# A change to a kernel

A Trainium2 kernel in Tile for eight cores. Each change is traced through the code before it is run; then its result is given, and at the end why.

## The inputs

From the reference program:

~~~python
kernel_name = 'mk_vit_tower_postln_d1_tok_img512_r4_fbab72'
~~~

The reference program's inputs, by name, type and shape, before any split over the cores:

~~~text
x: bfloat16 [64, 84, 84, 3]
L0_tok_conv_w: bfloat16 [16, 16, 15, 128]
L0_tok_conv_b: bfloat16 [128]
L0_tok_gamma: bfloat16 [128]
L0_tok_beta: bfloat16 [128]
L0_tok_dense_w: bfloat16 [128, 128]
L0_tok_dense_b: bfloat16 [128]
L0_attn_K1_w: bfloat16 [128, 128]
L0_attn_K1_b: bfloat16 [128]
L0_attn_Q1_w: bfloat16 [128, 128]
L0_attn_K2_w: bfloat16 [128, 128]
L0_attn_K2_b: bfloat16 [128]
L0_attn_Q2_w: bfloat16 [128, 128]
L0_attn_V_w: bfloat16 [128, 128]
L0_attn_lambda_q1: bfloat16 [8, 1]
L0_attn_lambda_k1: bfloat16 [8, 1]
L0_attn_lambda_q2: bfloat16 [8, 1]
L0_attn_lambda_k2: bfloat16 [8, 1]
L0_attn_gn_w: bfloat16 [128]
L0_attn_gn_b: bfloat16 [128]
L0_attn_out_w: bfloat16 [128, 128]
L0_attn_out_b: bfloat16 [128]
L0_ffn_gfc1_w: bfloat16 [128, 128]
L0_ffn_gfc1_b: bfloat16 [128]
L0_ffn_gfc2_w: bfloat16 [8, 128]
L0_ffn_gfc2_b: bfloat16 [8]
L0_ffn_W1: bfloat16 [512, 128]
L0_ffn_b1: bfloat16 [512]
L0_ffn_W2: bfloat16 [128, 512]
L0_ffn_b2: bfloat16 [128]
L0_ffn_ln_g: bfloat16 [128]
L0_ffn_ln_b: bfloat16 [128]
L0_ffn_tv_W1: bfloat16 [8, 512, 128]
L0_ffn_tv_b1: bfloat16 [8, 512]
L0_ffn_tv_W2: bfloat16 [8, 128, 512]
L0_ffn_tv_b2: bfloat16 [8, 128]
L0_ffn_tv_ln_g: bfloat16 [8, 128]
L0_ffn_tv_ln_b: bfloat16 [8, 128]
~~~

## The kernel

This version passes the check below. Lines that stand in the diff are not repeated here, as marked.

~~~python
import concourse.bass as bass
from concourse import mybir
from concourse.libnrt import PhysicalAddress
from concourse.replica_groups import logical_to_physical_core_id
from concourse.kernels.custom_comms.operand import get_peer_info
BF = mybir.dt.bfloat16
F32 = mybir.dt.float32
ACT = mybir.ActivationFunctionType
ALU = mybir.AluOpType
AX = mybir.AxisListType
def input_shard_spec():
    c8 = ("core_a", "core_b", "hbm")
    return {"x": (c8, None, None, None), "L0_ffn_tv_W1": (c8, None, None), "L0_ffn_tv_W2": (c8, None, None)}
def _t(h):
    return h[tuple(slice(None) for _ in h.shape)]
def _d(h, offset, dims):
    return bass.AP(_t(h).tensor, offset, [list(d) for d in dims])
def kernel(tc, ins, outs):
    nc = tc.nc
    I = lambda n: ins[n]
    out = outs[0]
    with tc.sbuf_pool(name="sb", bufs=1) as sb, tc.psum_pool(name="ps", bufs=1) as ps:
        ncnt = [0]
        def S(shape, dt, name):
            return sb.tile(shape, dt, name=name)
        def PB(bank, shape, dt, name):
            ncnt[0] += 1
            return ps.tile(shape, dt, name=f"{name}_{ncnt[0]}", offset=2048 * bank)
        nc.scalar.preload_act_table_set("natural_log_exp_and_others")
        xt = S([40, 5 + 18 * 252], BF, "xt")
        nc.vector.memset(xt[0:8, 0:257], 0.0)
        onesq = S([128, 512], BF, "onesq")
        nc.vector.memset(onesq[:], 1.0)
        wc = S([128, 2, 5, 384], BF, "wc")
        nc.sync.dma_start(out=xt[8:40, 2:4541], in_=_d(I("x"), 15 * 252 - 3, [[4032, 4], [21168, 8], [1, 4539]]))
        nc.sync.dma_start(out=xt[0:8, 257:4541], in_=_d(I("x"), 0, [[21168, 8], [1, 4284]]))
        for h in range(2):
            nc.sync.dma_start(
                out=wc[:, h, :, :],
                in_=_d(I("L0_tok_conv_w"), h * 128 * 1920, [[1920, 128], [1, 1920]]),
            )
        xq = S([40, 2, 18, 54], BF, "xq")
        xqc = S([40, 3 * 972 + 64], BF, "xqc")
        nc.vector.memset(xqc[:, 2916:2980], 0.0)
        wrm = PB(7, [128, 512], F32, "wrm")
        for i in range(8):
            nc.tensor.matmul(wrm[:], onesq[:, 0:128], onesq[:], start=True, stop=True)
        ident = S([128, 128], BF, "ident")
        nc.gpsimd.memset(ident[:], 1.0)
        nc.gpsimd.affine_select(out=ident[:], in_=ident[:], compare_op=ALU.is_equal, fill=0.0, base=0,
                                pattern=[[-1, 128]], channel_multiplier=1)
        PBASE = 56
        pm = S([128, 336], BF, "pm")
        nc.vector.memset(pm[:], 0.0)
        nc.vector.tensor_copy(
            pm[:, PBASE:PBASE + 144].rearrange("p (a b) -> p a b", a=8)[:, :, 0:16],
            ident[:].rearrange("p (a b) -> p a b", a=8),
        )
        vec = S([8, 128], BF, "vec")
        for i, n in enumerate(["L0_tok_dense_b", "L0_attn_out_b", "L0_tok_conv_b", "L0_tok_gamma", "L0_tok_beta",
                               "L0_attn_gn_w", "L0_attn_gn_b", "L0_ffn_gfc1_b"]):
            nc.gpsimd.dma_start(out=vec[i:i + 1, :], in_=_d(I(n), 0, [[128, 1], [1, 128]]))
        wn = S([128, 8, 128], BF, "wn")
        wnames = ["L0_attn_Q1_w", "L0_attn_Q2_w", "L0_attn_K1_w", "L0_attn_K2_w", "L0_attn_V_w", "L0_attn_out_w", "L0_ffn_gfc1_w"]
        dw = S([128, 128], BF, "dw")
        nc.sync.dma_start(out=dw[:], in_=_t(I("L0_tok_dense_w")))
        for i, n in enumerate(wnames):
            nc.sync.dma_start(out=wn[:, i, :], in_=_t(I(n)))
        nc.sync.dma_start(out=wn[0:8, 7, :], in_=_t(I("L0_ffn_gfc2_w")))
        w1n = S([128, 2, 4, 128], BF, "w1n")
        w2n = S([128, 2, 512], BF, "w2n")
        nc.sync.dma_start(out=w1n[:, 0, :, :], in_=_d(I("L0_ffn_tv_W1"), 0, [[512, 128], [1, 512]]))
        nc.sync.dma_start(out=w2n[:, 0, :], in_=_d(I("L0_ffn_tv_W2"), 0, [[512, 128], [1, 512]]))
        nc.sync.dma_start(out=w1n[:, 1, :, :], in_=_d(I("L0_ffn_W1"), 0, [[512, 128], [1, 512]]))
# ... lines 75 to 84 stand in the diff
        tvb1 = S([8, 512], BF, "tvb1")
        tvb2 = S([9, 128], BF, "tvb2")
        b1r = S([1, 512], BF, "b1r")
# ... lines 88 to 94 stand in the diff
        nc.sync.dma_start(out=b1r[:], in_=_d(I("L0_ffn_b1"), 0, [[512, 1], [1, 512]]))
        nc.sync.dma_start(out=tvb2[0:8, :], in_=_t(I("L0_ffn_tv_b2")))
# ... lines 97 to 107 stand in the diff
        nc.gpsimd.memset(qt[:], 0.0)
# ... lines 109 to 125 stand in the diff
            nc.gpsimd.memset(gmat[32 * g:32 * g + 32, 32 * g:32 * g + 32], 1.0 / 800.0)
# ... lines 127 to 132 stand in the diff
            if j == 0:
                nc.vector.memset(xq[:, 0, :, 0:3], 0.0)
        for j in (3, 4, 2):
            d_ = xqc[:, (j - 2) * 972:(j - 1) * 972].rearrange("p (c r x) -> p c r x", c=3, r=18)
            s_ = bass.AP(xt[:].tensor, 2 + 48 * j, [[xb, 40], [1, 3], [252, 18], [3, 18]])
            if j == 2:
                nc.vector.tensor_copy(d_, s_)
            else:
                nc.scalar.activation(d_, s_, ACT.Copy)
        xk = S([126, 3, 3, 200], BF, "xk")
        xkf = xk[:].rearrange("p g c t -> p (g c) t")
        xp = PB(0, [128, 2, 1024], BF, "xp")
        GR = [7, 7, 4]
        def xtr(j, t):
            g, c = divmod(t, 3)
            n = GR[g]
            m = 18 * n
            if j < 2:
                src = bass.AP(xq[:].tensor, j * 972 + g * 378 + c, [[xq[:].ap[0][0], 40], [3, m]])
            else:
                m = 128
                src = xqc[:, (j - 2) * 972 + c * 324 + g * 126:(j - 2) * 972 + c * 324 + g * 126 + 128]
            bk, tt = (0, t) if t < 5 else (1, t - 5)
            nc.tensor.transpose(xp[0:m, bk, tt * 200 + j * 40:tt * 200 + j * 40 + 40], src, ident[0:40, 0:40])
        we = S([128, 3, 384], BF, "we")
        SH = [(0, 0), (0, -1), (0, 1), (-1, 0), (1, 0)]
        fp = [PB(4 + g, [128, 384], F32, "fp") for g in range(3)]
        M = [128, 128, 72]
        folds = [(hf, g, i) for hf, g in [(0, 0), (0, 1), (1, 1), (1, 2)] for i in range(5)]
        def fold(hf, g, i):
            a, b = SH[i]
            off = PBASE + (7 * g - 8 * hf - 1 - a) * 18 - 1 - b
            nc.tensor.matmul(fp[g][0:M[g], :], pm[:, off:off + M[g]],
                             bass.AP(wc[:].tensor, hf * 1920 + i * 384, [[wc[:].ap[0][0], 128], [1, 384]]),
                             start=(i == 0 and (hf == 0 or g == 2)), stop=(i == 4 and (hf == 1 or g == 0)))
        for j in (0, 1, 3, 2, 4):
            for t in range(9):
                xtr(j, t)
        for f in folds:
            fold(*f)
        nc.vector.tensor_copy(xkf[:, 0:5, :], xp[0:126, 0, 0:1000].rearrange("p (t c) -> p t c", t=5))
        nc.scalar.activation(xkf[:, 5:6, :], xp[0:126, 1, 0:200].rearrange("p (t c) -> p t c", t=1), ACT.Copy)
        nc.scalar.activation(we[:, 0, :], fp[0][:], ACT.Copy)
        nc.scalar.activation(xkf[0:72, 6:9, :], xp[0:72, 1, 200:800].rearrange("p (t c) -> p t c", t=3), ACT.Copy)
# ... lines 177 to 225 stand in the diff
            K = [126, 126, 72][g]
            nc.tensor.matmul(yp[:], we[0:K, g, c * 128:c * 128 + 128], xk[0:K, g, c, :], start=(t == 0), stop=(t == 8))
# ... lines 228 to 235 stand in the diff
        nc.scalar.activation(sq[:], yc[:], ACT.Square)
        vp = PB(5, [128, 200], F32, "vp")
        nc.tensor.matmul(vp[:], onesq[:, 0:128], sq[:], start=True, stop=True)
        rs1 = S([128, 200], F32, "rs1")
        nc.scalar.activation(rs1[:], vp[:], ACT.Ln, bias=epst[:, 0:1], scale=1.0 / 128.0)
# ... lines 241 to 249 stand in the diff
        for u, dst in enumerate([wown, wbase]):
            tpw = PB(u, [128, 8, 128], BF, "tw")
            for ft in range(4):
                nc.tensor.transpose(tpw[:, ft, :], w1n[:, u, ft, :], ident[:])
                nc.tensor.transpose(tpw[:, 4 + ft, :], w2n[:, u, :].rearrange("p (f t) -> p t f", t=4)[:, ft, :], ident[:])
            if u == 0:
                nc.vector.tensor_copy(dst[:], tpw[:])
            else:
                nc.scalar.activation(dst[:, 0:4], tpw[:, 0:4], ACT.Copy)
                nc.scalar.activation(dst[:, 4:8], tpw[:, 4:8], ACT.Copy)
        with tc.collective(replica_groups=[list(range(8))], shared_outs=[wall[:]], sems=1) as cc:
            (recv,) = cc.sems
# ... lines 262 to 481 stand in the diff
~~~

## The check

Each version is built for the chip and then run in the instruction-level simulator with its race detector on. The run must end, and the outputs must be finite and agree with the reference within bounds. A version can fail by a data race, a semaphore race, a deadlock, NaN or inf, wrong values, a read of memory that it has not written, or a refusal by the build. The simulator fills memory that was never written with NaN and refuses most reads of bytes that still belong to an earlier tile. Tile gives a tile its slot at its first write; tiles of one tag take their slots in the order in which the code first writes them, while other ready work may be reordered; a deadlock over slots is found when the kernel is built.

## Change 1, to the kernel above

~~~diff
--- before.py
+++ after.py
@@ -75,10 +75,9 @@
         nc.sync.dma_start(out=w2n[:, 1, :], in_=_t(I("L0_ffn_W2")))
         cen = S([128, 128], BF, "cen")
         nc.gpsimd.tensor_scalar_add(cen[:], ident[:], -1.0 / 128.0)
-        kbrow = S([1, 2, 8, 2, 16], BF, "kbrow")
-        nc.gpsimd.memset(kbrow[:], 0.0)
+        kbrow = S([1, 8, 2, 16], BF, "kbrow")
         for m, n in enumerate(["L0_attn_K1_b", "L0_attn_K2_b"]):
-            nc.gpsimd.dma_start(out=kbrow[:, m, :, m, :], in_=_d(I(n), 0, [[128, 1], [16, 8], [1, 16]]))
+            nc.gpsimd.dma_start(out=kbrow[:, :, m, :], in_=_d(I(n), 0, [[128, 1], [16, 8], [1, 16]]))
         lamr = S([1, 4, 8], BF, "lamr")
         for i, n in enumerate(["L0_attn_lambda_q1", "L0_attn_lambda_q2", "L0_attn_lambda_k1", "L0_attn_lambda_k2"]):
             nc.gpsimd.dma_start(out=lamr[:, i, :], in_=_d(I(n), 0, [[8, 1], [1, 8]]))
@@ -88,7 +87,6 @@
         gb2c = S([8, 1], BF, "gb2c")
         gb2r = S([1, 8], BF, "gb2r")
         lnt = S([9, 2, 128], BF, "lnt")
-        lnr = S([1, 2, 128], BF, "lnr")
         nc.gpsimd.dma_start(out=gb2r[:], in_=_d(I("L0_ffn_gfc2_b"), 0, [[8, 1], [1, 8]]))
         nc.gpsimd.dma_start(out=gb2c[:], in_=_d(I("L0_ffn_gfc2_b"), 0, [[1, 8], [1, 1]]))
         nc.sync.dma_start(out=tvb1[:], in_=_t(I("L0_ffn_tv_b1")))
@@ -97,11 +95,12 @@
         nc.sync.dma_start(out=tvb2[8:9, :], in_=_d(I("L0_ffn_b2"), 0, [[128, 1], [1, 128]]))
         for i, (a, b) in enumerate([("L0_ffn_tv_ln_g", "L0_ffn_ln_g"), ("L0_ffn_tv_ln_b", "L0_ffn_ln_b")]):
             nc.sync.dma_start(out=lnt[0:8, i, :], in_=_t(I(a)))
-            nc.sync.dma_start(out=lnr[:, i, :], in_=_d(I(b), 0, [[128, 1], [1, 128]]))
             nc.sync.dma_start(out=lnt[8:9, i, :], in_=_d(I(b), 0, [[128, 1], [1, 128]]))
-        wq = S([128, 8, 2, 16], BF, "wq")
-        wk = S([128, 2, 8, 2, 16], BF, "wk")
-        nc.gpsimd.memset(wk[:], 0.0)
+        mrow = S([1, 2, 8, 2, 8], BF, "mrow")
+        nc.gpsimd.memset(mrow[:], 0.0)
+        mv_ = mrow[:].rearrange("p m a b c -> p m (a b c)").rearrange("p m (a t d) -> p m a t d", a=4, t=2)
+        for m in range(2):
+            nc.gpsimd.memset(mv_[:, m, :, m, :], 1.0)
         zt = S([128, 8, 32], BF, "zt")
         nc.gpsimd.memset(zt[:], 0.0)
         qt = S([128, 2, 8, 32], BF, "qt")
@@ -109,17 +108,13 @@
         kbd = S([128, 2, 8, 2, 25], BF, "kbd")
         vbd = S([128, 8, 2, 4, 16], BF, "vbd")
         nc.gpsimd.memset(vbd[:], 0.0)
-        at = [S([128, 2, 4, 32], BF, f"at{T}") for T in range(2)]
+        at = [S([128, 2, 2, 4, 32], BF, f"at{T}") for T in range(2)]
         for T in range(2):
             nc.gpsimd.memset(at[T][:], 0.0)
-        gx = S([9, 2, 25, 4], BF, "gx")
-        nc.gpsimd.memset(gx[:], 1.0)
-        coef = S([9, 100], BF, "coef")
-        nc.gpsimd.memset(coef[:], 1.0)
-        nc.gpsimd.affine_select(out=coef[:], in_=coef[:], compare_op=ALU.is_ge, fill=-8.0, base=7,
-                                pattern=[[0, 100]], channel_multiplier=-1)
-        onef = S([1, 128], F32, "onef")
-        nc.gpsimd.memset(onef[:], 1.0)
+        hones = S([128, 64], BF, "hones")
+        nc.gpsimd.memset(hones[:], 0.0)
+        for a in range(4):
+            nc.gpsimd.memset(hones[32 * a:32 * a + 32, 16 * a:16 * a + 16], 1.0)
         gmat = S([128, 128], F32, "gmat")
         nc.gpsimd.memset(gmat[:], 0.0)
         for g in range(4):
@@ -127,6 +122,16 @@
         epst = S([128, 2], F32, "epst")
         nc.vector.memset(epst[:, 0:1], 1e-3)
         nc.vector.memset(epst[:, 1:2], 1e-5)
+        gx = S([9, 2, 25, 4], BF, "gx")
+        nc.gpsimd.memset(gx[:], 1.0)
+        coef = S([9, 100], F32, "coef")
+        nc.gpsimd.memset(coef[:], 0.03)
+        nc.gpsimd.affine_select(out=coef[:], in_=coef[:], compare_op=ALU.is_ge, fill=1.0 - 8 * 0.03, base=7,
+                                pattern=[[0, 100]], channel_multiplier=-1)
+        lnf = S([9, 2, 128], F32, "lnf")
+        nc.gpsimd.tensor_copy(lnf[:], lnt[:])
+        onef = S([1, 128], F32, "onef")
+        nc.gpsimd.memset(onef[:], 1.0)
         xb = xt[:].ap[0][0]
         for j in range(2):
             nc.vector.tensor_copy(xq[:, j], bass.AP(xt[:].tensor, 2 + 48 * j, [[xb, 40], [252, 18], [1, 54]]))
@@ -177,49 +182,81 @@
         nc.vector.tensor_copy(we[:, 1, :], fp[1][:])
         nc.scalar.activation(we[0:72, 2, :], fp[2][0:72, :], ACT.Copy)
         cp = PB(3, [128, 512], F32, "cp")
+        wp = PB(2, [128, 8, 128], BF, "wp")
+        for i in range(5):
+            nc.tensor.transpose(wp[:, i, :], wn[:, i, :], ident[:])
+        wqk = S([128, 2, 8, 2, 16], BF, "wqk")
+        for u in range(2):
+            nc.vector.tensor_copy(wqk[:, u].rearrange("p h m d -> p m h d"), wp[:, 2 * u:2 * u + 2, :].rearrange("p m (h d) -> p m h d", h=8))
+        dwp = PB(0, [128, 128], BF, "dwp")
+        nc.tensor.transpose(dwp[:], dw[:], ident[:])
+        dwT = S([128, 128], BF, "dwT")
+        nc.scalar.activation(dwT[:], dwp[:], ACT.Copy)
         nc.tensor.matmul(cp[:, 272:280], vec[:], ident[0:8, 0:8], start=True, stop=True)
         colb = S([128, 8], BF, "colb")
         nc.scalar.activation(colb[:], cp[:, 272:280], ACT.Copy)
         cf = S([128, 8], F32, "cf")
         nc.vector.tensor_copy(cf[:], cp[:, 272:280])
-        wp = PB(2, [128, 8, 128], BF, "wp")
-        for i in range(7):
-            nc.tensor.transpose(wp[:, i, :], wn[:, i, :], ident[:])
-        nc.tensor.transpose(wp[:, 7, 0:8], wn[0:8, 7, :], ident[0:8, 0:8])
-        nc.vector.tensor_copy(wq[:].rearrange("p h m d -> p m h d"), wp[:, 0:2, :].rearrange("p m (h d) -> p m h d", h=8))
-        nc.vector.tensor_copy(bass.AP(wk[:].tensor, 0, [[wk[:].ap[0][0], 128], [272, 2], [32, 8], [1, 16]]),
-                              wp[:, 2:4, :].rearrange("p m (h d) -> p m h d", h=8))
-        wrest = S([128, 392], BF, "wrest")
-        nc.scalar.activation(wrest[:], wp[:].rearrange("p i d -> p (i d)")[:, 512:904], ACT.Copy)
-        wv, wo, wg1, wg2 = wrest[:, 0:128], wrest[:, 128:256], wrest[:, 256:384], wrest[:, 384:392]
-        wos = S([128, 128], BF, "wos")
-        nc.gpsimd.tensor_scalar_mul(wos[:], wo, cf[:, 5:6])
+        wcp = PB(1, [128, 512], F32, "wcp")
+        nc.tensor.matmul(wcp[:], dwT[:], wqk[:].rearrange("p u h m d -> p (u h m d)"), start=True, stop=True)
+        wcq = S([128, 2, 2, 128], BF, "wcq")
+        nc.scalar.activation(wcq[:].rearrange("p u g d -> p (u g d)"), wcp[:], ACT.Copy, scale=cf[:, 3:4])
         wd = S([128, 128], BF, "wd")
         nc.gpsimd.tensor_scalar_mul(wd[:], dw[:], cf[:, 3:4])
-        nc.tensor.matmul(cp[:, 0:1], dw[:], colb[:, 4:5], start=True, stop=True)
+        nc.tensor.matmul(cp[:, 290:291], dw[:], colb[:, 4:5], start=True, stop=True)
         zb = S([128, 1], F32, "zb")
-        nc.vector.tensor_add(zb[:], cp[:, 0:1], cf[:, 0:1])
-        nc.tensor.matmul(cp[0:1, 128:256], colb[:, 4:5], dw[:], start=True, stop=False)
-        nc.tensor.matmul(cp[0:1, 128:256], colb[:, 6:7], wo, start=False, stop=False)
-        nc.tensor.matmul(cp[0:1, 128:256], onesq[0:2, 0:1], vec[0:2, :], start=False, stop=True)
-        crow = S([1, 128], BF, "crow")
-        nc.scalar.activation(crow[:], cp[0:1, 128:256], ACT.Copy)
-        for ft in range(4):
-            nc.tensor.matmul(cp[:, 280 + ft:281 + ft], b1r[:].rearrange("p (f t) -> p t f", t=4)[:, ft, :], onesq[0:1, 0:1], start=True, stop=True)
-        b1f = S([128, 4], F32, "b1f")
-        nc.scalar.activation(b1f[:], cp[:, 280:284], ACT.Copy)
-        lmul = S([1, 2, 8], F32, "lmul")
-        nc.gpsimd.tensor_mul(lmul[:], lamr[:, 0:2, :], lamr[:, 2:4, :])
-        lexp = S([1, 2, 8], F32, "lexp")
-        nc.scalar.activation(lexp[:], lmul[:], ACT.Exp)
-        lrow = S([1, 2, 8], F32, "lrow")
-        nc.gpsimd.memset(lrow[:], 1.0)
-        nc.gpsimd.tensor_sub(lrow[:, 1, :], lexp[:, 1, :], lexp[:, 0, :])
-        nc.gpsimd.tensor_scalar_add(lrow[:, 1, :], lrow[:, 1, :], -0.2)
-        nc.tensor.matmul(cp[:, 256:272], onef[:], lrow[:].rearrange("p a b -> p (a b)"), start=True, stop=True)
-        lamt = S([128, 4, 2, 2], F32, "lamt")
-        nc.vector.tensor_copy(lamt[:].rearrange("p a g m -> p m g a"),
-                              cp[:, 256:272].rearrange("p (m g a) -> p m g a", m=2, g=2))
+        nc.vector.tensor_add(zb[:], cp[:, 290:291], cf[:, 0:1])
+        zbb = S([128, 1], BF, "zbb")
+        nc.vector.tensor_add(zbb[:], cp[:, 290:291], cf[:, 0:1])
+        for g in range(2):
+            w_ = wqk[:].rearrange("p u h m d -> p (u h m d)")
+            nc.tensor.matmul(cp[:, 284 + g:285 + g], w_[:, g * 128:g * 128 + 128], zbb[:], start=True, stop=True)
+            nc.tensor.matmul(cp[:, 286 + g:287 + g], w_[:, 256 + g * 128:384 + g * 128], zbb[:], start=True, stop=False)
+            nc.tensor.matmul(cp[:, 286 + g:287 + g], kbrow[:].rearrange("p h m d -> p (h m d)")[:, g * 128:g * 128 + 128], onesq[0:1, 0:1], start=False, stop=True)
+        for m in range(2):
+            nc.tensor.matmul(cp[:, 288 + m:289 + m], mrow[:, m].rearrange("p a b c -> p (a b c)"), onesq[0:1, 0:1], start=True, stop=True)
+        qkc = S([128, 6], F32, "qkc")
+        nc.vector.tensor_copy(qkc[:], cp[:, 284:290])
+        kbm = S([128, 2], F32, "kbm")
+        nc.vector.tensor_scalar_mul(kbm[:], qkc[:, 4:6], qkc[:, 3:4])
+        def late_prep():
+            for i in range(6, 7):
+                nc.tensor.transpose(wp[:, i, :], wn[:, i, :], ident[:])
+            nc.tensor.transpose(wp[:, 7, 0:8], wn[0:8, 7, :], ident[0:8, 0:8])
+            nc.tensor.transpose(wp[:, 5, :], wn[:, 5, :], ident[:])
+            wrest = S([128, 392], BF, "wrest")
+            nc.scalar.activation(wrest[:], wp[:].rearrange("p i d -> p (i d)")[:, 512:904], ACT.Copy)
+            wo = wrest[:, 128:256]
+            nc.tensor.matmul(cp[:, 0:128], dwT[:], cen[:], start=True, stop=True)
+            nc.tensor.matmul(cp[:, 128:256], wn[:, 5, :], cen[:], start=True, stop=True)
+            wdC = S([128, 128], BF, "wdC")
+            nc.scalar.activation(wdC[:], cp[:, 0:128], ACT.Copy, scale=cf[:, 3:4])
+            wosC = S([128, 128], BF, "wosC")
+            nc.scalar.activation(wosC[:], cp[:, 128:256], ACT.Copy, scale=cf[:, 5:6])
+            nc.tensor.matmul(cp[:, 291:292], wo, colb[:, 6:7], start=True, stop=True)
+            c1 = S([128, 1], F32, "c1")
+            nc.vector.tensor_add(c1[:], cp[:, 291:292], cf[:, 1:2])
+            c2 = S([128, 1], BF, "c2")
+            nc.vector.tensor_add(c2[:], c1[:], zb[:])
+            nc.tensor.matmul(cp[:, 292:293], cen[:], c2[:], start=True, stop=True)
+            for ft in range(4):
+                nc.tensor.matmul(cp[:, 280 + ft:281 + ft], b1r[:].rearrange("p (f t) -> p t f", t=4)[:, ft, :], onesq[0:1, 0:1], start=True, stop=True)
+            lmul = S([1, 2, 8], F32, "lmul")
+            nc.gpsimd.tensor_mul(lmul[:], lamr[:, 0:2, :], lamr[:, 2:4, :])
+            lexp = S([1, 2, 8], F32, "lexp")
+            nc.scalar.activation(lexp[:], lmul[:], ACT.Exp)
+            lneg = S([1, 8, 1], F32, "lneg")
+            nc.gpsimd.tensor_sub(lneg[:, :, 0], lexp[:, 1, :], lexp[:, 0, :])
+            nc.gpsimd.tensor_scalar_add(lneg[:], lneg[:], -0.2)
+            l16 = S([1, 8, 16], F32, "l16")
+            nc.gpsimd.tensor_copy(l16[:], lneg[:].to_broadcast([1, 8, 16]))
+            nc.tensor.matmul(cp[:, 293:294], l16[:].rearrange("p a b -> p (a b)"), onef[:, 0:1], start=True, stop=True)
+            nc.tensor.matmul(cp[:, 296:304], onesq[0:1, 0:128], gb2r[:], start=True, stop=True)
+            lc = S([128, 24], F32, "lc")
+            nc.vector.tensor_copy(lc[:], cp[:, 280:304])
+            gb2f = S([8, 1], F32, "gb2f")
+            nc.gpsimd.tensor_copy(gb2f[:], gb2c[:])
+            return wrest, wdC, wosC, lc, gb2f
         yp = PB(7, [128, 200], F32, "yp")
         for t in range(9):
             g, c = divmod(t, 3)
@@ -228,8 +265,7 @@
         yb = S([128, 8, 25], BF, "yb")
         ypv = yp[:].rearrange("p (j i b) -> p b i j", j=5, i=5)
         ybv = yb[:].rearrange("p b (i j) -> p b i j", i=5)
-        nc.scalar.activation(ybv[:, 0:4], ypv[:, 0:4], ACT.Identity, bias=cf[:, 2:3])
-        nc.vector.tensor_scalar_add(ybv[:, 4:8], ypv[:, 4:8], cf[:, 2:3])
+        nc.vector.tensor_scalar_add(ybv, ypv, cf[:, 2:3])
         yc = PB(4, [128, 200], F32, "yc")
         nc.tensor.matmul(yc[:], cen[:], yb[:].rearrange("p b s -> p (b s)"), start=True, stop=True)
         sq = S([128, 200], BF, "sq")
@@ -241,9 +277,181 @@
         nc.scalar.activation(rs1[:], rs1[:], ACT.Exp, scale=-0.5)
         yn = S([128, 200], BF, "yn")
         nc.vector.tensor_mul(yn[:], yc[:], rs1[:])
-        zp = PB(7, [128, 200], F32, "zp")
+        qp = PB(6, [128, 2, 200], F32, "qp")
+        kp = PB(7, [128, 2, 200], F32, "kp")
+        for g in range(2):
+            nc.tensor.matmul(qp[:, g, :], wcq[:, 0, g, :], yn[:], start=True, stop=True)
+            nc.tensor.matmul(kp[:, g, :], wcq[:, 1, g, :], yn[:], start=True, stop=True)
+        for g in range(2):
+            nc.scalar.activation(qt[:, g, :, 0:25], qp[:, g, :].rearrange("p (b s) -> p b s", b=8), ACT.Identity, bias=qkc[:, g:g + 1])
+            for m in range(2):
+                src = kp[:, g, :].rearrange("p (b s) -> p b s", b=8)
+                if g == 1 and m == 1:
+                    nc.scalar.activation(kbd[:, g, :, m, :], src, ACT.Identity, bias=kbm[:, m:m + 1], scale=qkc[:, 4 + m:5 + m])
+                else:
+                    nc.vector.tensor_scalar(kbd[:, g, :, m, :], src, qkc[:, 2 + g:3 + g], qkc[:, 4 + m:5 + m], op0=ALU.add, op1=ALU.mult)
+        sp = PB(4, [128, 4, 512], F32, "sp")
+        for T in range(2):
+            for i4 in range(4):
+                b = T * 4 + i4
+                for hg in range(2):
+                    for a in range(4):
+                        o_ = sp[32 * i4:32 * i4 + 32, a, T * 100 + hg * 50:T * 100 + hg * 50 + 50]
+                        nc.tensor.matmul(o_, qt[32 * a:32 * a + 32, hg, b, :],
+                                         kbd[32 * a:32 * a + 32, hg, b].rearrange("p m k -> p (m k)"),
+                                         start=True, stop=True, tile_position=(32 * a, 32 * i4))
+        def smax(T):
+            sv = sp[:, :, T * 100:T * 100 + 100].rearrange("p a (g k) -> p a g k", k=25)
+            mx = S([128, 4, 4, 1], F32, f"mx{T}")
+            nc.vector.tensor_reduce(out=mx[:, :, :, 0], in_=sv, op=ALU.max, axis=AX.X)
+            e0 = S([128, 4, 4, 25], F32, f"e0{T}")
+            nc.vector.tensor_sub(e0[:], sv, mx[:].to_broadcast([128, 4, 4, 25]))
+            nc.scalar.activation(at[T][:, :, :, :, 0:25].rearrange("p g m a k -> p a (g m) k"), e0[:], ACT.Exp, scale=0.25)
+        smax(0)
+        zp = PB(3, [128, 200], F32, "zp")
         nc.tensor.matmul(zp[:], wd[:], yn[:], start=True, stop=True)
         nc.scalar.activation(zt[:, :, 0:25], zp[:].rearrange("p (b s) -> p b s", b=8), ACT.Identity, bias=zb[:, 0:1])
+        wrest, wdC, wosC, lc, gb2f = late_prep()
+        wv, wg1, wg2 = wrest[:, 0:128], wrest[:, 256:384], wrest[:, 384:392]
+        vps = PB(2, [128, 8, 2, 16], F32, "vps")
+        for b in range(8):
+            for a in range(4):
+                nc.tensor.matmul(vps[32 * a:32 * a + 32, b], zt[:, b, :],
+                                 wv.rearrange("p (g a d) -> p a g d", g=2, a=4)[:, a], start=True, stop=True)
+        for a in range(4):
+            e = slice(32 * a, 32 * a + 32)
+            nc.scalar.activation(vbd[e, :, :, a, :], vps[e], ACT.Copy)
+        smax(1)
+        on = S([128, 2, 25, 4], BF, "on")
+        def attn(T):
+            tp = PB(T, [128, 4, 128], BF, f"tp{T}")
+            for q in range(4):
+                nc.tensor.transpose(tp[:, q, :], at[T][:].rearrange("p g m a k -> p (g m) (a k)")[:, q, :], ident[:])
+            att = S([128, 2, 2, 128], BF, f"att{T}")
+            nc.vector.tensor_copy(att[:, 0].rearrange("p m q -> p (m q)"), tp[:, 0:2, :].rearrange("p m q -> p (m q)"))
+            nc.scalar.activation(att[:, 1].rearrange("p m q -> p (m q)"), tp[:, 2:4, :].rearrange("p m q -> p (m q)"), ACT.Copy)
+            atv = att[:].rearrange("p g m (i q) -> p g m i q", i=4)
+            op = PB(2 + T, [128, 2, 2, 4, 32], F32, f"op{T}")
+            for hg in range(2):
+                h = slice(64 * hg, 64 * hg + 64)
+                nc.tensor.matmul(op[h, 1, :, :, 0:25], hones[:], atv[:, hg, :, :, 0:25], start=True, stop=True)
+                for i4 in range(4):
+                    nc.tensor.matmul(op[h, 0, :, i4, 0:25], vbd[:, T * 4 + i4, hg].rearrange("p a d -> p (a d)"),
+                                     atv[:, hg, :, i4, 0:25], start=True, stop=True)
+            rS = S([128, 2, 4, 25], F32, f"rS{T}")
+            nc.scalar.activation(rS[:], op[:, 1, :, :, 0:25], ACT.Ln)
+            nc.scalar.activation(rS[:], rS[:], ACT.Exp, scale=-1.0)
+            ow = S([128, 2, 4, 25], F32, f"ow{T}")
+            nc.vector.tensor_mul(ow[:], op[:, 0, :, :, 0:25], rS[:])
+            o = S([128, 4, 25], F32, f"o{T}")
+            nc.vector.scalar_tensor_tensor(o[:], ow[:, 1], lc[:, 13:14], ow[:, 0], op0=ALU.mult, op1=ALU.add)
+            osq = S([128, 4, 25], F32, f"osq{T}")
+            nc.scalar.activation(osq[:], o[:], ACT.Square)
+            st = S([128, 2, 4], F32, f"st{T}")
+            nc.vector.tensor_reduce(out=st[:, 0, :], in_=o[:], op=ALU.add, axis=AX.X)
+            nc.vector.tensor_reduce(out=st[:, 1, :], in_=osq[:], op=ALU.add, axis=AX.X)
+            gp = PB(4 + T, [128, 8, 1], F32, f"gp{T}")
+            nc.tensor.matmul(gp[:, :, 0], gmat[:], st[:].rearrange("p a b -> p (a b)"), start=True, stop=True)
+            gv = S([128, 4], F32, f"gv{T}")
+            nc.scalar.activation(gv[:], gp[:, 0:4, 0], ACT.Square)
+            nc.vector.tensor_sub(gv[:], gp[:, 4:8, 0], gv[:])
+            grs = S([128, 4, 1], F32, f"grs{T}")
+            nc.scalar.activation(grs[:, :, 0], gv[:], ACT.Ln, bias=epst[:, 1:2])
+            nc.scalar.activation(grs[:], grs[:], ACT.Exp, scale=-0.5)
+            oc = S([128, 4, 25], F32, f"oc{T}")
+            nc.vector.tensor_sub(oc[:], o[:], gp[:, 0:4, :].to_broadcast([128, 4, 25]))
+            nc.vector.tensor_mul(on[:, T].rearrange("p s i -> p i s"), oc[:], grs[:].to_broadcast([128, 4, 25]))
+        hx = S([128, 2, 25, 4], BF, "hx")
+        def ln2(T):
+            rp = PB(6 + T, [128, 100], F32, f"rp{T}")
+            nc.tensor.matmul(rp[:], wdC[:], yn[:].rearrange("p (t i s) -> p t s i", t=2, i=4)[:, T], start=True, stop=False)
+            nc.tensor.matmul(rp[:], wosC[:], on[:, T].rearrange("p s i -> p (s i)"), start=False, stop=True)
+            s2 = S([128, 100], BF, f"s2{T}")
+            nc.scalar.activation(s2[:], rp[:], ACT.Square, bias=lc[:, 12:13])
+            v2 = PB(4 + T, [128, 100], F32, f"v2{T}")
+            nc.tensor.matmul(v2[:], onesq[:, 0:128], s2[:], start=True, stop=True)
+            r2 = S([128, 100], F32, f"r2{T}")
+            nc.scalar.activation(r2[:], v2[:], ACT.Ln, bias=epst[:, 1:2], scale=1.0 / 128.0)
+            nc.scalar.activation(r2[:], r2[:], ACT.Exp, scale=-0.5)
+            nc.vector.scalar_tensor_tensor(hx[:, T].rearrange("p s i -> p (s i)"), rp[:], lc[:, 12:13], r2[:], op0=ALU.add, op1=ALU.mult)
+        G = [S([128, 8, 4], BF, f"G{T}") for T in range(2)]
+        xg = [S([128, 8, 25, 4], BF, f"xg{T}") for T in range(2)]
+        def gscale(dst, src, T, e0=0, e1=8):
+            n = e1 - e0
+            s_ = bass.AP(src.tensor, src.offset, [[src.ap[0][0], 128], [0, n], [4, 25], [1, 4]])
+            g_ = bass.AP(G[T][:].tensor, 4 * e0, [[G[T][:].ap[0][0], 128], [4, n], [0, 25], [1, 4]])
+            nc.vector.tensor_mul(dst[:, e0:e1], s_, g_)
+        def gates(T):
+            hT = hx[:, T].rearrange("p s i -> p (s i)")
+            gh = PB(6 + T, [128, 100], F32, f"gh{T}")
+            nc.tensor.matmul(gh[:], wg1, hT, start=True, stop=True)
+            ghr = S([128, 25, 4], F32, f"ghr{T}")
+            nc.scalar.activation(ghr[:].rearrange("p s i -> p (s i)"), gh[:], ACT.Relu, bias=cf[:, 7:8])
+            ghs = S([128, 4], F32, f"ghs{T}")
+            nc.vector.tensor_reduce(out=ghs[:], in_=ghr[:].rearrange("p s i -> p i s"), op=ALU.add, axis=AX.X)
+            pr = S([128, 8, 4], BF, f"pr{T}")
+            wg2b = bass.AP(wrest[:].tensor, 384, [[wrest[:].ap[0][0], 128], [1, 8], [0, 4]])
+            ghsb = bass.AP(ghs[:].tensor, 0, [[ghs[:].ap[0][0], 128], [0, 8], [1, 4]])
+            nc.vector.tensor_mul(pr[:], wg2b, ghsb)
+            ghb = S([128, 4], BF, f"ghb{T}")
+            nc.gpsimd.tensor_copy(ghb[:], ghs[:])
+            gq = PB(4 + T, [128, 64], F32, f"gq{T}")
+            nc.tensor.matmul(gq[:, 0:32], onesq[:, 0:128], pr[:].rearrange("p e b -> p (e b)"), start=True, stop=True)
+            nc.tensor.matmul(gq[0:8, 32:36], wg2, ghb[:], start=True, stop=True)
+            gb = bass.AP(lc[:].tensor, 16, [[lc[:].ap[0][0], 128], [1, 8], [0, 4]])
+            nc.vector.scalar_tensor_tensor(G[T][:], gq[:, 0:32].rearrange("p (e b) -> p e b", e=8), 1.0 / 25.0, gb, op0=ALU.mult, op1=ALU.add)
+            gscale(xg[T], hx[:, T], T, 0, 4)
+            gscale(xg[T], hx[:, T], T, 4, 8)
+            gqb = bass.AP(gq[:].tensor, gq[:].offset + 32, [[gq[:].ap[0][0], 8], [0, 25], [1, 4]])
+            nc.scalar.activation(gx[0:8, T], gqb, ACT.Identity, bias=gb2f[:, 0:1], scale=1.0 / 25.0)
+        lp = None
+        lng = S([100, 128], F32, "lng")
+        mine = S([100, 2, 128], BF, "mine")
+        hr = [S([128, 4, 100], BF, f"hr{T}") for T in range(2)]
+        hg_ = [[S([128, 8, 25, 4], BF, f"hg{T}{ft}") for ft in range(4)] for T in range(2)]
+        fo, hq = [None, None], [None, None]
+        def rstd(varap, eps_i, name):
+            r = S([varap.shape[0], 1], F32, name)
+            nc.scalar.activation(r[:], varap, ACT.Ln, bias=epst[0:varap.shape[0], eps_i:eps_i + 1])
+            nc.scalar.activation(r[:], r[:], ACT.Exp, scale=-0.5)
+            return r
+        def stats(src, name):
+            s6 = S([100, 6], F32, name + "s")
+            nc.vector.bn_stats(s6[:], src)
+            mv = S([100, 2], F32, name + "m")
+            nc.vector.bn_aggr(mv[:], s6[:])
+            return mv
+        def f1(T, ft):
+            fps = PB(ft % 2, [128, 100], F32, f"f1{T}{ft}")
+            nc.tensor.matmul(fps[:], wbase[:, ft, :], hx[:, T].rearrange("p s i -> p (s i)"), start=True, stop=False)
+            for e in range(8):
+                nc.tensor.matmul(fps[:], wall[:, e, ft, :], xg[T][:, e].rearrange("p s i -> p (s i)"), start=False, stop=False)
+            nc.tensor.matmul(fps[:], tvb1[:].rearrange("p (f t) -> p t f", t=4)[:, ft, :], gx[0:8, T].rearrange("p s i -> p (s i)"), start=False, stop=True)
+            nc.scalar.activation(hr[T][:, ft, :], fps[:], ACT.Relu, bias=lc[:, ft:ft + 1])
+            gscale(hg_[T][ft], hr[T][:, ft, :], T)
+        def f2(T, ft):
+            if ft == 0:
+                fo[T] = PB(2 + T, [100, 128], F32, f"fo{T}")
+                nc.tensor.matmul(fo[T][:], hx[:, T].rearrange("p s i -> p (s i)"), ident[:], start=True, stop=False)
+                nc.tensor.matmul(fo[T][:], gx[:, T].rearrange("p s i -> p (s i)"), tvb2[:], start=False, stop=False)
+            nc.tensor.matmul(fo[T][:], hr[T][:, ft, :], wbase[:, 4 + ft, :], start=False, stop=False)
+            for e in range(8):
+                nc.tensor.matmul(fo[T][:], hg_[T][ft][:, e].rearrange("p s i -> p (s i)"), wall[:, e, 4 + ft, :],
+                                 start=False, stop=(ft == 3 and e == 7))
+        def resid(T):
+            hq[T] = PB(6 + T, [100, 128], F32, f"hq{T}")
+            nc.tensor.matmul(hq[T][:], coef[:], lnf[:, 1, :], start=True, stop=False)
+            nc.tensor.matmul(hq[T][:], hx[:, T].rearrange("p s i -> p (s i)"), ident[:], start=False, stop=True)
+        def ln34(T):
+            mv = stats(fo[T][:], f"l3{T}")
+            r = rstd(mv[:, 1:2], 1, f"r3{T}")
+            t1 = S([100, 128], F32, f"t1{T}")
+            nc.vector.scalar_tensor_tensor(t1[:], fo[T][:], mv[:, 0:1], lng[:], op0=ALU.subtract, op1=ALU.mult)
+            t2 = S([100, 128], F32, f"t2{T}")
+            nc.vector.scalar_tensor_tensor(t2[:], t1[:], r[:, 0:1], hq[T][:], op0=ALU.mult, op1=ALU.add)
+            mv = stats(t2[:], f"l4{T}")
+            r = rstd(mv[:, 1:2], 1, f"r4{T}")
+            nc.vector.tensor_scalar(mine[:, T, :], t2[:], mv[:, 0:1], r[:, 0:1], op0=ALU.subtract, op1=ALU.mult)
         wown = S([128, 8, 128], BF, "wown")
         wbase = S([128, 8, 128], BF, "wbase")
         wall = S([128, 8, 8, 128], BF, "wall")
@@ -262,220 +470,38 @@
             inc = cc.remote_dma_broadcast_einops(wall[:].rearrange("p e w d -> p e (w d)"), wown[:].rearrange("p w d -> p (w d)"),
                                                  remote_sem=recv, repeat="R p f -> S p R f")
             cc.wait_inc(recv, inc, acquire=[wall[:]])
-        ztv = zt[:, :, 0:25]
-        qp = PB(6, [128, 2, 8, 25], F32, "qp")
-        for hg in range(2):
-            nc.tensor.matmul(qp[:, hg], wq[:, hg * 4:hg * 4 + 4].rearrange("p a m d -> p (a m d)"), ztv, start=True, stop=True)
-        kp = PB(4, [128, 2, 512], F32, "kp")
-        for hg in range(2):
-            for m in range(2):
-                o_ = kp[:, hg, m * 200:m * 200 + 200]
-                nc.tensor.matmul(o_, wk[:, m, hg * 4:hg * 4 + 4].rearrange("p a m d -> p (a m d)"), ztv, start=True, stop=False)
-                nc.tensor.matmul(o_, kbrow[:, m, hg * 4:hg * 4 + 4].rearrange("p a m d -> p (a m d)"),
-                                 bass.AP(onesq[:].tensor, 0, [[onesq[:].ap[0][0], 1], [0, 2], [1, 100]]), start=False, stop=True)
-        vps = PB(0, [128, 8, 2, 16], F32, "vps")
-        for b in range(8):
-            for a in range(4):
-                nc.tensor.matmul(vps[32 * a:32 * a + 32, b], zt[:, b, :],
-                                 wv.rearrange("p (g a d) -> p a g d", g=2, a=4)[:, a], start=True, stop=True)
-        nc.scalar.activation(qt[:, :, :, 0:25], qp[:], ACT.Copy)
-        for hg in range(2):
-            dst = kbd[:, hg].rearrange("p b m k -> p m b k")
-            srcv = kp[:, hg, 0:400].rearrange("p (m b k) -> p m b k", m=2, b=8)
-            if hg == 0:
-                nc.vector.tensor_copy(dst, srcv)
-            else:
-                nc.scalar.activation(dst, srcv, ACT.Copy)
-        vv = vps[:]
-        for a in range(4):
-            e = slice(32 * a, 32 * a + 32)
-            if a % 2 == 0:
-                nc.vector.tensor_copy(vbd[e, :, :, a, :], vv[e])
-            else:
-                nc.scalar.activation(vbd[e, :, :, a, :], vv[e], ACT.Copy)
-        sp = PB(4, [128, 4, 512], F32, "sp")
+        attn(0)
+        attn(1)
+        ln2(0)
+        gates(0)
+        ln2(1)
+        gates(1)
+        f1(0, 0); f1(0, 1); f2(0, 0); f1(0, 2); f2(0, 1); f1(0, 3); f2(0, 2)
+        f1(1, 0); f2(0, 3); f1(1, 1); f2(1, 0); f1(1, 2); f2(1, 1); f1(1, 3); f2(1, 2); f2(1, 3)
+        lp = PB(6, [100, 128], F32, "lp")
+        nc.tensor.matmul(lp[:], coef[:], lnf[:, 0, :], start=True, stop=True)
+        nc.scalar.activation(lng[:], lp[:], ACT.Copy)
         for T in range(2):
-            for i4 in range(4):
-                b = T * 4 + i4
-                for hg in range(2):
-                    for a in range(4):
-                        o_ = sp[32 * i4:32 * i4 + 32, a, T * 100 + hg * 50:T * 100 + hg * 50 + 50]
-                        nc.tensor.matmul(o_, qt[32 * a:32 * a + 32, hg, b, :],
-                                         kbd[32 * a:32 * a + 32, hg, b].rearrange("p m k -> p (m k)"),
-                                         start=True, stop=True, tile_position=(32 * a, 32 * i4))
-        ap_ = [None, None]
-        for T in range(2):
-            sv = sp[:, :, T * 100:T * 100 + 100].rearrange("p a (g k) -> p a g k", k=25)
-            mx = S([128, 4, 4, 1], F32, f"mx{T}")
-            nc.vector.tensor_reduce(out=mx[:, :, :, 0], in_=sv, op=ALU.max, axis=AX.X)
-            e0 = S([128, 4, 4, 25], F32, f"e0{T}")
-            nc.vector.tensor_sub(e0[:], sv, mx[:].to_broadcast([128, 4, 4, 25]))
-            e1 = S([128, 4, 4, 25], BF, f"e1{T}")
-            nc.scalar.activation(e1[:], e0[:], ACT.Exp, scale=0.25)
-            sm = S([128, 4, 4, 1], F32, f"sm{T}")
-            nc.vector.tensor_reduce(out=sm[:, :, :, 0], in_=e1[:], op=ALU.add, axis=AX.X)
-            nc.vector.reciprocal(sm[:], sm[:])
-            nc.vector.tensor_mul(sm[:, :, :, 0], sm[:, :, :, 0], lamt[:].rearrange("p a g m -> p a (g m)"))
-            e2 = S([128, 4, 2, 2, 25], BF, f"e2{T}")
-            nc.vector.tensor_mul(e2[:].rearrange("p a g m k -> p a (g m) k"), e1[:], sm[:].to_broadcast([128, 4, 4, 25]))
-            nc.vector.tensor_add(at[T][:, :, :, 0:25].rearrange("p g a k -> p a g k"), e2[:, :, :, 0, :], e2[:, :, :, 1, :])
-            tp = PB(T, [128, 2, 128], BF, f"tp{T}")
-            for hg in range(2):
-                nc.tensor.transpose(tp[:, hg, :], at[T][:, hg].rearrange("p a k -> p (a k)"), ident[:])
-            att = S([128, 2, 128], BF, f"att{T}")
-            nc.scalar.activation(att[:], tp[:], ACT.Copy)
-            ap_[T] = att
-        op = PB(0, [128, 2, 512], F32, "op")
-        for T in range(2):
-            for i4 in range(4):
-                for hg in range(2):
-                    nc.tensor.matmul(op[64 * hg:64 * hg + 64, T, i4 * 25:i4 * 25 + 25],
-                                     vbd[:, T * 4 + i4, hg].rearrange("p a d -> p (a d)"),
-                                     ap_[T][:, hg, 32 * i4:32 * i4 + 25], start=True, stop=True)
-        opv = op[:, :, 0:100].rearrange("p t (i s) -> p t i s", i=4)
-        st = S([128, 2, 8], F32, "st")
-        osq = S([128, 2, 4, 25], F32, "osq")
-        nc.scalar.activation(osq[:], opv, ACT.Square)
-        nc.vector.tensor_reduce(out=st[:, 0, :].rearrange("p (t i) -> p t i", t=2), in_=opv, op=ALU.add, axis=AX.X)
-        nc.vector.tensor_reduce(out=st[:, 1, :].rearrange("p (t i) -> p t i", t=2), in_=osq[:], op=ALU.add, axis=AX.X)
-        gp = PB(4, [128, 16], F32, "gp")
-        nc.tensor.matmul(gp[:], gmat[:], st[:].rearrange("p a b -> p (a b)"), start=True, stop=True)
-        gm = S([128, 2, 4, 1], F32, "gm")
-        nc.vector.tensor_copy(gm[:, :, :, 0], gp[:, 0:8].rearrange("p (t i) -> p t i", t=2))
-        gv = S([128, 8], F32, "gv")
-        nc.vector.tensor_mul(gv[:], gm[:].rearrange("p t i o -> p (t i o)"), gm[:].rearrange("p t i o -> p (t i o)"))
-        nc.vector.tensor_sub(gv[:], gp[:, 8:16], gv[:])
-        nc.scalar.activation(gv[:], gv[:], ACT.Ln, bias=epst[:, 1:2])
-        grs = S([128, 2, 4, 1], F32, "grs")
-        nc.scalar.activation(grs[:].rearrange("p t i o -> p (t i o)"), gv[:], ACT.Exp, scale=-0.5)
-        oc = S([128, 2, 4, 25], F32, "oc")
-        nc.vector.tensor_sub(oc[:], opv, gm[:].to_broadcast([128, 2, 4, 25]))
-        on = S([128, 2, 4, 25], BF, "on")
-        nc.vector.tensor_mul(on[:], oc[:], grs[:].to_broadcast([128, 2, 4, 25]))
-        h1 = S([100, 2, 128], BF, "h1")
-        hx = S([128, 2, 25, 4], BF, "hx")
-        def rstd(varap, eps_i, name):
-            r = S([varap.shape[0], 1], F32, name)
-            nc.scalar.activation(r[:], varap, ACT.Ln, bias=epst[0:varap.shape[0], eps_i:eps_i + 1])
-            nc.scalar.activation(r[:], r[:], ACT.Exp, scale=-0.5)
-            return r
-        def stats(src, name):
-            s6 = S([100, 6], F32, name + "s")
-            nc.vector.bn_stats(s6[:], src)
-            mv = S([100, 2], F32, name + "m")
-            nc.vector.bn_aggr(mv[:], s6[:])
-            return mv
-        for T in range(2):
-            rp = PB(5 + T, [100, 128], F32, f"rp{T}")
-            nc.tensor.matmul(rp[:], yn[:, T * 100:T * 100 + 100], wd[:], start=True, stop=False)
-            nc.tensor.matmul(rp[:], onesq[0:1, 0:100], crow[:], start=False, stop=False)
-            nc.tensor.matmul(rp[:], on[:, T].rearrange("p i s -> p (i s)"), wos[:], start=False, stop=True)
-            mv = stats(rp[:], f"l2{T}")
-            r = rstd(mv[:, 1:2], 1, f"r2{T}")
-            nc.vector.tensor_scalar(h1[:, T, :], rp[:], mv[:, 0:1], r[:, 0:1], op0=ALU.subtract, op1=ALU.mult)
-            hp = PB(7, [128, 100], BF, f"hp{T}")
-            nc.tensor.transpose(hp[:], h1[:, T, :], ident[0:100, 0:100])
-            nc.vector.tensor_copy(hx[:, T].rearrange("p s i -> p i s"), hp[:].rearrange("p (i s) -> p i s", i=4))
-        hxf = hx[:].rearrange("p t s i -> p (t s i)")
-        gh = PB(4, [128, 200], F32, "gh")
-        nc.tensor.matmul(gh[:], wg1, hxf, start=True, stop=True)
-        ghr = S([128, 2, 25, 4], F32, "ghr")
-        nc.scalar.activation(ghr[:].rearrange("p t s i -> p (t s i)"), gh[:], ACT.Relu, bias=cf[:, 7:8])
-        ghs = S([128, 8], F32, "ghs")
-        nc.vector.tensor_reduce(out=ghs[:].rearrange("p (t i) -> p t i", t=2), in_=ghr[:].rearrange("p t s i -> p t i s"), op=ALU.add, axis=AX.X)
-        ghb = S([128, 8], BF, "ghb")
-        nc.vector.tensor_copy(ghb[:], ghs[:])
-        pr = S([128, 8, 8], BF, "pr")
-        wg2b = bass.AP(wrest[:].tensor, 384, [[wrest[:].ap[0][0], 128], [1, 8], [0, 8]])
-        ghsb = bass.AP(ghs[:].tensor, 0, [[ghs[:].ap[0][0], 128], [0, 8], [1, 8]])
-        nc.vector.tensor_mul(pr[:], wg2b, ghsb)
-        gq = PB(4, [128, 128], F32, "gq")
-        nc.tensor.matmul(gq[:, 0:64], onesq[:, 0:128], pr[:].rearrange("p e b -> p (e b)"), start=True, stop=True)
-        nc.tensor.matmul(gq[0:8, 64:72], wg2, ghb[:], start=True, stop=True)
-        G = S([128, 8, 8], BF, "G")
-        nc.vector.scalar_tensor_tensor(G[:].rearrange("p e b -> p (e b)"), gq[:, 0:64], 1.0 / 25.0, gate_bias(nc, sb, ps, S, PB, gb2r, onesq)[:], op0=ALU.mult, op1=ALU.add)
-        gb2f = S([8, 1], F32, "gb2f")
-        nc.vector.tensor_copy(gb2f[:], gb2c[:])
-        gT = S([8, 8], F32, "gT")
-        nc.vector.tensor_scalar(gT[:], gq[0:8, 64:72], 1.0 / 25.0, gb2f[:, 0:1], op0=ALU.mult, op1=ALU.add)
-        gTb = bass.AP(gT[:].tensor, 0, [[gT[:].ap[0][0], 8], [4, 2], [0, 25], [1, 4]])
-        nc.vector.tensor_copy(gx[0:8], gTb)
-        xg = S([128, 8, 2, 25, 4], BF, "xg")
-        def gscale(dst, src, T):
-            pstep = src.ap[0][0]
-            s_ = bass.AP(src.tensor, src.offset + T * 100, [[pstep, 128], [0, 8], [4, 25], [1, 4]])
-            g_ = bass.AP(G[:].tensor, T * 4, [[G[:].ap[0][0], 128], [8, 8], [0, 25], [1, 4]])
-            nc.vector.tensor_mul(dst[:, :, T], s_, g_)
-        for T in range(2):
-            gscale(xg, hx[:], T)
-        fo = [PB(5 + T, [100, 128], F32, f"fo{T}") for T in range(2)]
-        for T in range(2):
-            nc.tensor.matmul(fo[T][:], hx[:, T].rearrange("p s i -> p (s i)"), ident[:], start=True, stop=False)
-            nc.tensor.matmul(fo[T][:], gx[:, T].rearrange("p s i -> p (s i)"), tvb2[:], start=False, stop=False)
-        hr = S([128, 4, 200], BF, "hr")
-        hg_ = [S([128, 8, 2, 25, 4], BF, f"hg{ft}") for ft in range(4)]
-        def f1(ft):
-            fps = PB(ft % 2, [128, 200], F32, f"f1{ft}")
-            nc.tensor.matmul(fps[:], wbase[:, ft, :], hxf, start=True, stop=False)
-            nc.tensor.matmul(fps[:], tvb1[:].rearrange("p (f t) -> p t f", t=4)[:, ft, :], gx[0:8].rearrange("p t s i -> p (t s i)"), start=False, stop=False)
-            for e in range(8):
-                nc.tensor.matmul(fps[:], wall[:, e, ft, :], xg[:, e].rearrange("p t s i -> p (t s i)"), start=False, stop=(e == 7))
-            nc.scalar.activation(hr[:, ft, :], fps[:], ACT.Relu, bias=b1f[:, ft:ft + 1])
-            for T in range(2):
-                gscale(hg_[ft], hr[:, ft, :].rearrange("p (t s i) -> p t s i", t=2, s=25), T)
-        def f2(ft):
-            for T in range(2):
-                nc.tensor.matmul(fo[T][:], hr[:, ft, T * 100:T * 100 + 100], wbase[:, 4 + ft, :], start=False, stop=False)
-                for e in range(8):
-                    nc.tensor.matmul(fo[T][:], hg_[ft][:, e, T].rearrange("p s i -> p (s i)"), wall[:, e, 4 + ft, :],
-                                     start=False, stop=(ft == 3 and e == 7))
-        f1(0); f1(1); f2(0); f1(2); f2(1); f1(3); f2(2); f2(3)
-        lp = PB(7, [100, 2, 256], F32, "lp")
-        nc.tensor.matmul(lp[:, 0, :], coef[:], lnt[:].rearrange("p a b -> p (a b)"), start=True, stop=True)
-        nc.tensor.matmul(lp[:, 1, :], onesq[0:1, 0:100], lnr[:].rearrange("p a b -> p (a b)"), start=True, stop=True)
-        lg = S([100, 2, 128], F32, "lg")
-        nc.scalar.activation(lg[:].rearrange("p a b -> p (a b)"), lp[:, 0, :], ACT.Copy, scale=0.03)
-        nc.vector.tensor_add(lg[:].rearrange("p a b -> p (a b)"), lg[:].rearrange("p a b -> p (a b)"), lp[:, 1, :])
-        mine = S([100, 2, 128], BF, "mine")
-        hl = S([100, 2, 128], F32, "hl")
-        hq = PB(4, [100, 2, 128], F32, "hq")
-        for T in range(2):
-            nc.tensor.matmul(hq[:, T, :], hx[:, T].rearrange("p s i -> p (s i)"), ident[:], start=True, stop=True)
-            nc.vector.tensor_add(hl[:, T, :], hq[:, T, :], lg[:, 1, :])
-        for T in range(2):
-            mv = stats(fo[T][:], f"l3{T}")
-            r = rstd(mv[:, 1:2], 1, f"r3{T}")
-            t1 = S([100, 128], F32, f"t1{T}")
-            nc.vector.scalar_tensor_tensor(t1[:], fo[T][:], mv[:, 0:1], lg[:, 0, :], op0=ALU.subtract, op1=ALU.mult)
-            t2 = S([100, 128], F32, f"t2{T}")
-            nc.vector.scalar_tensor_tensor(t2[:], t1[:], r[:, 0:1], hl[:, T, :], op0=ALU.mult, op1=ALU.add)
-            mv = stats(t2[:], f"l4{T}")
-            r = rstd(mv[:, 1:2], 1, f"r4{T}")
-            nc.vector.tensor_scalar(mine[:, T, :], t2[:], mv[:, 0:1], r[:, 0:1], op0=ALU.subtract, op1=ALU.mult)
-        every = S([100, 2, 8, 128], BF, "every")
-        nc.gpsimd.memset(every[:], 0.0)
-        with tc.collective(replica_groups=[list(range(8))], shared_outs=[every[:]], sems=2) as cc:
+            resid(T)
+        ln34(0)
+        ln34(1)
+        land = tc.dram_tile([1600, 128], BF, name="land")
+        ld = land[:]
+        with tc.collective(replica_groups=[list(range(8))], shared_outs=[ld], sems=2) as cc:
             for arm in tc.SwitchCoreId([mybir.EngineType.Pool], n=256):
                 rank = arm.logical % 8
                 base = arm.logical - rank
                 addr = [PhysicalAddress.from_phys(logical_to_physical_core_id(base + r, arm.node_id_4), arm.node_id_4) for r in range(8)]
                 to = get_peer_info(arm.pa, addr[0])
                 for T in range(2):
-                    cc.remote_dma(every[:, T, rank, :], mine[:, T, :], remote_sem=cc.sems[T], pid=to.peer_pid,
+                    dst = bass.AP(ld.tensor, ld.offset + rank * 25600 + T * 12800, [[128, 25], [3200, 4], [1, 128]])
+                    cc.remote_dma(dst, mine[:, T, :], remote_sem=cc.sems[T], pid=to.peer_pid,
                                   routing_id=to.peer_routing_id, dma_engine_mask=to.peer_dma_mask)
                 if rank == 0:
                     inc = sum(get_peer_info(p, addr[0]).peer_dma_mask.bit_count() for p in addr)
                     for T in range(2):
-                        cc.wait_inc(cc.sems[T], inc, acquire=[every[:, T]])
+                        cc.wait_inc(cc.sems[T], inc, acquire=[bass.AP(ld.tensor, ld.offset + T * 12800, [[25600, 8], [1, 12800]])])
         for T in range(2):
-            for i4 in range(4):
-                src = bass.AP(every[:].tensor, i4 * every[:].ap[0][0] + T * 1024, [[4 * every[:].ap[0][0], 25], [128, 8], [1, 128]])
-                (nc.sync if i4 % 2 == 0 else nc.scalar).dma_start(
-                    out=_d(out, T * 12800 + i4 * 3200, [[128, 25], [25600, 8], [1, 128]]), in_=src)
-def gate_bias(nc, sb, ps, S, PB, gb2r, onesq):
-    bp = PB(3, [128, 8], F32, "bp")
-    nc.tensor.matmul(bp[:], onesq[0:1, 0:128], gb2r[:], start=True, stop=True)
-    b = S([128, 64], F32, "b2bc")
-    src = bass.AP(bp[:].tensor, bp[:].offset, [[bp[:].ap[0][0], 128], [1, 8], [0, 8]])
-    nc.vector.tensor_copy(b[:].rearrange("p (e b) -> p e b", e=8), src)
-    return b
+            (nc.sync if T == 0 else nc.scalar).dma_start(
+                out=_d(out, T * 12800, [[25600, 8], [1600, 8], [1, 1600]]),
+                in_=bass.AP(ld.tensor, ld.offset + T * 12800, [[25600, 8], [1600, 8], [1, 1600]]))
~~~

### Trace

1. The hunks in order.
 - Constants: `kbrow` becomes [1,8,2,16] and loses its memset; `lnr`, `wq`, `wk` go; `mrow`, `hones`, `lnf` come; `at` grows to [128,2,2,4,32]; `coef` becomes F32.
 - Preparation: `wcq`, `qkc`, `kbm` are new; `late_prep` writes `wp` (bank 2) and `cp` (bank 3); `dwp` is in bank 0, `wcp` in bank 1.
 - The bias add on `ypv` becomes one VectorE instruction.
 - Attention: `qp` bank 6, `kp` bank 7, `sp` banks 4-7, `zp` bank 3, `vps` bank 2, `tp` 0/1, `op` 2/3, `gp` 4/5.
 - Later: `rp`, `gh`, `hq` in 6/7, `v2`, `gq` in 4/5, `fo` in 2/3, `lp` in 6.
 - Tail: the SBUF tile `every` with its memset is replaced by the DRAM tile `land`; two final DMAs instead of eight.

2. `kbrow`. Does the lost memset leave holes? The two DMAs write `kbrow[:, :, m, :]` for m = 0 and 1, 128 elements each, 256 in all. Every element is written.

3. `mrow` and the masks. `mv_[:, m, :, m, :]` sets 4 × 16 ones in each row of 128. Column `288 + m` of `cp` becomes a 0/1 mask for channels ordered (h, m, d). `kbd` is `(k + bias) * mask`; the ScalarE arm uses scale `qkc[:, 5:6]` and bias `kbm[:, 1:2]` = mask × `qkc[:, 3:4]`, which is the same value for g = 1. Consistent.

4. Accumulation bits in bank 3. Columns `286 + g` open with `start=True, stop=False`, and the next matmul written is their `start=False`. The Trainium skill's PSUM page says that a first-flag matmul clears the bits of the whole bank on its quadrants, so a third matmul between them would lose the sum. For g = 0 and g = 1 the pair is adjacent in the code, and both write the same column, which orders them. The next opener, `284 + g` or `288 + m`, writes the same bank on the same engine after the pair, in queue order. No fault shows.

5. Is `wp` complete at its read? The first loop writes slots 0 to 4. `late_prep` writes 6, then 8 columns of slot 7, then 5. The copy reads flat 512:904, that is slots 4, 5, 6 and columns 0:8 of slot 7. All written.

6. Is `zp` against `cp` a slot deadlock? `zp = PB(3, ...)` is first written before `late_prep()` in the code, and `late_prep` still uses `cp` in the same bank. So `zp` cannot have its slot until the `lc` copy is done. Does anything in `late_prep` need `zp`? Its inputs are `wn`, `dwT`, `cen`, `cf`, `colb`, `zb`, `b1r`, `lamr`, `onef`, `gb2r` and `gb2c`; none comes from `zt`. They are ready work and may run first. `vps` then takes bank 2 after `wrest` has read `wp`. No cycle follows from the printed dependencies, provided the ready work is taken ahead of the blocked matmul.

7. Columns of `cp` read by `lc`. The line is `nc.vector.tensor_copy(lc[:], cp[:, 280:304])`, 24 columns. The writers are:
 - 280-283 by the four `b1r` matmuls;
 - 284-285 and 286-287 by the two g trips;
 - 288-289 by the two m trips;
 - 290 by `dw` with `colb[:, 4:5]`;
 - 291 by `wo`; 292 by `cen` with `c2`; 293 by `l16`;
 - 296-303 by `gb2r`, written as `cp[:, 296:304]`.
 
 Nothing writes 294 or 295. The other writes to `cp` are 272:280, 0:128 and 128:256, none of which reach them.

8. Could an earlier tile or another instruction have filled columns 294-295? Bank 3 has no earlier tile in the printed lines: `xp` is 2 × 1024 bf16, 4096 bytes, banks 0-1; `fp` uses 4, 5, 6; `wrm` uses 7. A start matmul clears bits, not data, and writes only the columns its output names. So on all 128 partitions the VectorE copy reads two fp32 words never written, on every schedule. The uses of `lc` are 0-3, 12, 13 and 16-23, so the NaN in `lc[:, 14:16]` goes no further; but the read itself is of unwritten memory, which the check names as a failure.

9. Attention shapes. `at` keeps zeros in k = 25..31 by its memset; `hones` sums 32 rows per head into 16 columns, so the pads add nothing. `op` is 2 × 2 × 4 × 32 × 4 = 2048 bytes, one bank. `op[h, 1, :, :, 0:25]` is 200 columns on 64 partitions; the `vbd` matmuls write 50 columns for each i4 of 0..3. All of the 0:25 reads are covered. `ow` reads one PSUM tensor and one SBUF tensor, within the VectorE limit.

10. Banks later. `gp0` needs `sp` released, and `smax(1)` stands before `attn(0)`. `gh` follows the last reader of `rp` in the code, and `gq` follows `v2`. `lp` in bank 6 is read into `lng` before `hq[0]` is written. Slots 2 and 3 pass from `op` to `fo` after `ow` has read them. No later use of an older tile appears.

11. `coef` and `lnf`. Rows 0-7 hold 0.03 and row 8 holds 0.76, against the old 0.03 × (-8) plus 1 × `lnr`. Equal. `lnf` copies all nine rows of `lnt`, each of which has a DMA.

12. The tail. Rank r writes `land` on core 0 at r·25600 + T·12800, 25 × 4 × 128 elements; partition 4s + i goes to i·3200 + s·128, and the last address is 204799 of 204800. Core 0 waits on both semaphores over exactly the ranges read. What do the other seven cores read? The old code had `nc.gpsimd.memset(every[:], 0.0)`; `land` has no fill, and all the remote writes go to `addr[0]`. Every core runs the two final DMAs, so on ranks 1-7 they read DRAM that nothing on that core wrote. Whether those outputs are compared is not shown, but the read is again of unwritten bytes.

13. Weighing. Step 7 is certain on every schedule and is met early, on every core. Step 12 is a second read of the same class, met at the end on seven cores. Step 6 is only a scheduling question without a cycle. The forecast is that the `lc` copy is refused as a read of never-written PSUM; the chance of passing rests on unused NaN columns being tolerated.

Verdict before the run: it reads memory that it has not written, or goes out of bounds (chance of passing: 23 in 100).

### Result

The version read memory that it had not written, or went out of bounds.

~~~text
concourse.bass_interp.WorkerFailure: Worker process crashed during simulation: 1 (exit code 1), 3 (exit code 1)
Worker 1 raised RuntimeError: Attempt to read data for psum tensor cp_6_304 (id: 6) accessed memory that's partially uninitialized
(The other workers' errors are in this exception's `raised`, and on stderr.)
~~~

## Trying a fix

Steps 7 and 8 found it: `cp_6_304` is the tile `cp`, the sixth that `PB` names, and `lc` reads its columns 294 and 295, which nothing writes. Step 12 found the same slip in `land` on ranks 1 to 7. The repair reads only written columns and zeros `land`.

~~~diff
--- before.py
+++ after.py
@@ -254,5 +254,6 @@
             nc.tensor.matmul(cp[:, 296:304], onesq[0:1, 0:128], gb2r[:], start=True, stop=True)
             lc = S([128, 24], F32, "lc")
-            nc.vector.tensor_copy(lc[:], cp[:, 280:304])
+            nc.vector.tensor_copy(lc[:, 0:14], cp[:, 280:294])
+            nc.vector.tensor_copy(lc[:, 16:24], cp[:, 296:304])
             gb2f = S([8, 1], F32, "gb2f")
             nc.gpsimd.tensor_copy(gb2f[:], gb2c[:])
@@ -488,4 +489,7 @@
         land = tc.dram_tile([1600, 128], BF, name="land")
         ld = land[:]
+        lz = S([128, 1600], BF, "lz")
+        nc.gpsimd.memset(lz[:], 0.0)
+        nc.sync.dma_start(out=bass.AP(ld.tensor, ld.offset, [[1600, 128], [1, 1600]]), in_=lz[:])
         with tc.collective(replica_groups=[list(range(8))], shared_outs=[ld], sems=2) as cc:
             for arm in tc.SwitchCoreId([mybir.EngineType.Pool], n=256):
~~~

The two copies take 14 and 8 written columns, and every use of `lc` lies in them. The fill covers 128 × 1600 = 204800 elements, all of `land`, and stands before the collective as the old memset of `every` did. It adds 3200 bytes per partition, less than the 4096 that `every` took. The risks are the ordering of the fill against remote writes, and a later fault in attention or the tail that the first one hid. Chance of passing: 77 in 100.

The patched version passed the check.

The run confirms that with both hunks nothing unwritten is read; it was not run on a chip. The patch removes the read of columns 294 and 295: the two copies take only written columns. Every value of `lc` that the kernel uses is the same as before, so for `lc` the patch satisfies the check and mends no result. It gives up one single copy and no part of the change. Moving the `gb2r` matmul to `cp[:, 294:302]`, with `gb` starting at 14 and the copy ending at column 302, would have kept one copy. The fill of `land` was not tested alone, so its need is not proven.

## Why change 1 failed

The rule is the check's own: a copy's read of never-written memory, such as that of `cp` here, fails, even where the value is not used. Before the change, the copies out of `cp` each took a range that matmuls had filled, such as `cp[:, 280:284]` for `b1f`, and the gate bias had its own tile `bp`. For the tail, `nc.gpsimd.memset(every[:], 0.0)` gave every rank written bytes to send out.

On a chip the copy would be harmless. The code uses `lc` columns 0-3, 12, 13 and 16-23, never 14 or 15, so stale PSUM words would go nowhere. Only the checker objects (not run on a chip).

The trace in hindsight. The forecast was right, and steps 7 and 8 decided it. Step 6's list of inputs leaves out `ident` and `onesq`, which do not come from `zt` either. Step 6 leaned on ready work being taken ahead of the blocked `zp` matmul; the build reached simulation, so no slot deadlock was found there. Step 4 leaned on "adjacent in the code"; the patched version keeps those lines and passes. Step 12's `land`, read unfilled on ranks 1-7, is filled from `lz` before the collective in the patched version. Whether that read alone would have failed was not run.

To carry over. When small results share one PSUM tile at hand-picked columns and a single copy takes the whole range, list the writer of each column: a gap that no instruction writes fails the written-memory check even if its copy is never used.
